# A change to a kernel

A Trainium2 kernel in Tile for eight cores. Each change is traced through the code before it is run; then its result is given, and at the end why.

## The inputs

From the reference program:

~~~python
kernel_name = 'mk_hybrid_d1_jaxref_r4_00306e'
~~~

The reference program's inputs, by name, type and shape, before any split over the cores:

~~~text
L0_attn_a_x: bfloat16 [1, 4096, 256]
L0_attn_a_Wq: bfloat16 [256, 256]
L0_attn_a_Wk: bfloat16 [256, 256]
L0_attn_a_Wv: bfloat16 [256, 256]
L0_attn_a_Wo: bfloat16 [256, 256]
L0_attn_a_bo: bfloat16 [256]
L0_attn_a_denom_bias: bfloat16 [1, 16, 1, 1]
L0_attn_b_q_proj_weight: bfloat16 [256, 256]
L0_attn_b_k_proj_weight: bfloat16 [256, 256]
L0_attn_b_v_proj_weight: bfloat16 [256, 256]
L0_attn_b_o_proj_weight: bfloat16 [256, 256]
L0_ffn_phi_w: bfloat16 [2048, 256]
L0_ffn_phi_b: bfloat16 [2048]
L0_ffn_expert_w: bfloat16 [64, 256, 256]
L0_ffn_expert_b: bfloat16 [64, 256]
~~~

## The kernel

This version passes the check below. Parts that the changes do not touch are left out, as marked.

~~~python
from contextlib import ExitStack
import concourse.bass as bass
from concourse import mybir
BF = mybir.dt.bfloat16
F32 = mybir.dt.float32
ACTF = mybir.ActivationFunctionType
# ... lines 7 to 13 stand in the diff
        "L0_attn_a_denom_bias": (None, m, None, None),
        "L0_ffn_expert_w": (m, None, None),
        "L0_ffn_expert_b": (m, None),
    }
def kernel(tc, ins, outs):
    nc = tc.nc
    V, S, G, PE, SP = nc.vector, nc.scalar, nc.gpsimd, nc.tensor, nc.sync
    out = outs[0]
    PSUM = bass.MemoryType.PSUM
    st = ExitStack()
    const = st.enter_context(tc.tile_pool(name="const", bufs=1))
    work = st.enter_context(tc.tile_pool(name="work", bufs=2))
    psS = st.enter_context(tc.tile_pool(name="psS", bufs=2, space=PSUM))
    psO = st.enter_context(tc.tile_pool(name="psO", bufs=1, space=PSUM))
    def exchange(dst, src, repeat=None, rearrange=None):
        with tc.collective(replica_groups=G8, shared_outs=[dst], sems=1) as cc:
            (recv,) = cc.sems
            inc = cc.remote_dma_broadcast_einops(
                dst, src, remote_sem=recv, repeat=repeat, rearrange=rearrange
            )
            cc.wait_inc(recv, inc, acquire=[dst])
    pid = SP.partition_id()
    x_sb = [const.tile([128, 256], F32, name="x_sb%d" % t) for t in range(4)]
    x_ld = [const.tile([128, 256], BF, name="x_ld%d" % t) for t in range(4)]
    xv = ins["L0_attn_a_x"][0].rearrange("(t r p) d -> t r p d", r=8, p=128)
    for t in range(4):
        SP.dma_start(out=x_ld[t][:], in_=xv[t, bass.ds(pid, 1)].rearrange("o p d -> (o p) d"))
    wn = {}
    for key, nm, eng in (
        ("qA", "L0_attn_a_Wq", S), ("kA", "L0_attn_a_Wk", S), ("vA", "L0_attn_a_Wv", S),
# ... lines 44 to 46 left out
    ):
        t_ = const.tile([128, 2, 256], BF, name="wn_" + key)
        eng.dma_start(out=t_[:], in_=ins[nm][:, :].rearrange("(o p) i -> p o i", p=128))
        wn[key] = t_
    phn = const.tile([128, 16, 256], BF, name="phn", tag="XTX")
    SP.dma_start(out=phn[:], in_=ins["L0_ffn_phi_w"][:, :].rearrange("(o p) i -> p o i", p=128))
    phb = const.tile([128, 2048], BF, name="phb")
    G.memset(phb[:], 0.0)
    SP.dma_start(out=phb[0:1, :], in_=ins["L0_ffn_phi_b"][:].partition_broadcast(1))
    ew = const.tile([128, 8, 2, 256], BF, name="ew")
    SP.dma_start(out=ew[:], in_=ins["L0_ffn_expert_w"][:, :, :].rearrange("n (k p) h -> p n k h", p=128))
    eb = const.tile([128, 2, 256], BF, name="eb")
# ... lines 59 to 61 left out
    bo = const.tile([128, 256], BF, name="bo")
    SP.dma_start(out=bo[:], in_=ins["L0_attn_a_bo"][:].partition_broadcast(128))
    db_ld = const.tile([128, 2], BF, name="db_ld")
    SP.dma_start(out=db_ld[:], in_=ins["L0_attn_a_denom_bias"][0, :, 0, 0].partition_broadcast(128))
    edb = const.tile([128, 2], F32, name="edb")
    def diag_fill(ap, pattern, base):
        G.affine_select(out=ap, in_=ap, pattern=pattern, compare_op=ALU.not_equal, fill=1.0,
                        base=base, channel_multiplier=1)
    ident = const.tile([128, 128], BF, name="ident")
    V.memset(ident[:], 0.0)
    diag_fill(ident[:], [[-1, 128]], 0)
    ones = const.tile([128, 128], BF, name="ones")
# ... lines 74 to 81 stand in the diff
    VA = [const.tile([128, 8, 2, 32], BF, name="VA%d" % t) for t in range(4)]
    U32 = mybir.dt.uint32
    for t in range(4):
        if t < 2:
            V.memset(QA[t][:].bitcast(U32), 0)
# ... lines 87 to 93 stand in the diff
    diag_fill(fold[:], [[-1, 64]], 0)
    diag_fill(fold[:], [[-1, 64]], -64)
    QT = [const.tile([128, 8, 128], BF, name="QT%d" % t) for t in range(4)]
    KT = [const.tile([128, 8, 128], BF, name="KT%d" % t) for t in range(4)]
    S.activation(out=edb[:], in_=db_ld[:], func=ACTF.Exp)
    WT = {a: const.tile([128, 2, 8, 3, 32], BF, name="WT" + a) for a in "AB"}
    WoT = {a: const.tile([32, 8, 256], BF, name="WoT" + a) for a in "AB"}
    phT = const.tile([128, 2, 2048], BF, name="phT")
    misc = dict(tag="misc")
    def prep_qkv(a):
        for qi, q in enumerate("qkv"):
            w = wn[q + a]
            ps = psO.tile([128, 2, 256], BF, name="wps", **misc)
            for i in range(2):
# ... lines 108 to 113 stand in the diff
            ps = psO.tile([32, 4, 256], BF, name="wps2", **misc)
            for r in range(4):
                for o in range(2):
# ... lines 117 to 122 stand in the diff
                ps = psO.tile([128, 1024], BF, name="wps3", **misc)
# ... lines 124 to 163 stand in the diff
        for T in range(8):
            for h in range(2):
                rows = slice(32 * h, 32 * h + 16)
                nk = 8 * t + T + 1
                mxs = work.tile([128, 9], F32, name="mxs")
                n = 0
                for k0 in range(0, nk, 4):
                    w = min(4, nk - k0)
                    ps = psS.tile([128, 512], F32, name="rmp", tag="sps")
                    PE.matmul(ps[:, 0:w * 128], lhsT=QT[t][rows, T],
                              rhs=KT[k0 // 8][rows, k0 % 8:k0 % 8 + w].rearrange("p t c -> p (t c)"),
                              start=True, stop=True)
                    if k0 + w == nk:
                        d = slice((w - 1) * 128, w * 128)
                        V.tensor_tensor(out=ps[:, d], in0=ps[:, d], in1=neg[:], op=ALU.add)
                    V.tensor_reduce(out=mxs[:, n:n + 1], in_=ps[:, 0:w * 128], axis=AX.X, op=ALU.max)
                    n += 1
                m = work.tile([128, 1], F32, name="mrow")
                hi = work.tile([128, 2], BF, name="mhi")
                V.tensor_reduce(out=m[:], in_=mxs[:, 0:n], axis=AX.X, op=ALU.max)
                V.tensor_scalar(out=hi[:, 0:1], in0=m[:], scalar1=-1.0, scalar2=None, op0=ALU.mult)
                V.scalar_tensor_tensor(out=hi[:, 1:2], in0=m[:], scalar=-1.0, in1=hi[:, 0:1],
                                       op0=ALU.mult, op1=ALU.subtract)
                for u in range(2):
                    V.tensor_copy(out=QAv[:, T, u, h, 16:18], in_=hi[:])
    def build(a, t):
        QAv = QA[t][:].rearrange("p T (u h c) -> p T u h c", u=2, h=2)
        KAv = KA[t][:].rearrange("p T (u h c) -> p T u h c", u=2, h=2)
        Rq = RX[t][:, :, 0:32].rearrange("p T (h c) -> p T h c", c=16)
# ... lines 193 to 214 stand in the diff
    TOT = CHK[:, 128:192].rearrange("p (j k) -> p j k", j=8)
# ... lines 216 to 330 stand in the diff
            if j % 2 == 0:
# ... lines 332 to 358 stand in the diff
    xns = {}
    ys = []
    xTs = {}
    def logits(ps, xT, q):
# ... lines 363 to 411 stand in the diff
        S.activation(out=E[t][:, q * 512:(q + 1) * 512], in_=lt[:], func=ACTF.Exp)
        mq = work.tile([128, 32], F32, name="mq")
        V.tensor_reduce(out=mq[:], in_=ps[:].rearrange("p (n k) -> p k n", k=32), axis=AX.X, op=ALU.max)
        if q == 0:
            mcs[t] = work.tile([128, 32], F32, name="mc")
            V.tensor_copy(out=mcs[t][:], in_=mq[:])
        else:
            V.tensor_tensor(out=mcs[t][:], in0=mcs[t][:], in1=mq[:], op=ALU.max)
    def shifted_exp_c(t, dst):
# ... lines 421 to 476 stand in the diff
        for u in range(2):
            V.bn_stats(out=stats[:, u], in_=xt[:, u])
            V.bn_aggr(out=mv[:, u], in_=stats[:, u])
        V.tensor_scalar(out=rstd[:], in0=mv[:, :, 1], scalar1=1e-5, scalar2=None, op0=ALU.add)
        G.tensor_tensor(out=rstd[:], in0=rstd[:], in1=mhalf[:, 0:2], op=ALU.pow)
        for u in range(2):
            V.tensor_scalar(out=xt[:, u], in0=xt[:, u], scalar1=mv[:, u, 0:1], scalar2=rstd[:, u:u + 1],
                            op0=ALU.subtract, op1=ALU.mult)
        thb = work.tile([128, 2, 256], BF, name="thb", bufs=1)
        S.activation(out=thb[:], in_=xt[:], func=ACTF.Tanh)
        tp = psO.tile([128, 2, 256], BF, name="thp", **misc)
        for i in range(2):
            for u in range(2):
                PE.transpose(tp[:, i, u * 128:(u + 1) * 128], thb[:, u, i * 128:(i + 1) * 128], ident[:])
        thT = work.tile([128, 2, 256], BF, name="thT", bufs=1)
        V.tensor_copy(out=thT[:], in_=tp[:])
        yp = psS.tile([128, 2, 256], F32, name="yp", tag="sps")
        for n in range(8):
            for i in range(2):
                PE.matmul(yp[32 * (n % 4):32 * (n % 4) + 32, n // 4], lhsT=thT[:, i, n * 32:(n + 1) * 32],
                          rhs=ew[:, n, i], start=(i == 0), stop=(i == 1), skip_group_check=True)
        yb = work.tile([128, 514], BF, name="yb", bufs=1)
        if a == "B":
# ... lines 500 to 502 left out
        V.tensor_tensor(out=yb[:, 0:512], in0=yp[:].rearrange("p u d -> p (u d)"), in1=eb[:].rearrange("p u d -> p (u d)"), op=ALU.add)
        YR = const.tile([128, 8, 514], BF, name="YR", tag="XR")
        exchange(YR[:], yb[:], repeat="R p f -> S p R f")
        ys.append(YR)
    def in_range(yb):
        ok = work.tile([128, 960], BF, name="ok", tag="s1", bufs=1)
        V.tensor_scalar(out=ok[:], in0=CHK[:], scalar1=1e35, scalar2=None, op0=ALU.is_le)
        V.scalar_tensor_tensor(out=ok[:], in0=CHK[:], scalar=1e-30, in1=ok[:], op0=ALU.is_ge, op1=ALU.mult)
        okm = work.tile([128, 1], BF, name="okm")
        V.tensor_reduce(out=okm[:], in_=ok[:], axis=AX.X, op=ALU.min)
        V.tensor_scalar(out=yb[:, 512:514], in0=okm[:].broadcast_to([128, 2]), scalar1=0.5, scalar2=None,
                        op0=ALU.is_lt)
    def out_of_range():
        ps = psO.tile([128, 8], F32, name="flp", **misc)
        PE.matmul(ps[:], lhsT=ones[:], rhs=ys[-1][:, :, 512], start=True, stop=True)
        fl = work.tile([128, 1], F32, name="fl")
        V.tensor_reduce(out=fl[:], in_=ps[:], axis=AX.X, op=ALU.add)
# ... lines 520 to 564 stand in the diff
    bad = out_of_range()
    slow = True
    E = [const.tile([128, 2048], BF, name="E%d" % t) for t in range(4)]
    D[0:3] = E[0:3]
    with tc.If(bad > 0):
        network()
    st.close()
~~~

## The check

Each version is built for the chip and then run in the instruction-level simulator with its race detector on. The run must end, and the outputs must be finite and agree with the reference within bounds. A version can fail by a data race, a semaphore race, a deadlock, NaN or inf, wrong values, a read of memory that it has not written, or a refusal by the build. The simulator fills memory that was never written with NaN and refuses most reads of bytes that still belong to an earlier tile. Tile gives a tile its slot at its first write; tiles of one tag take their slots in the order in which the code first writes them, while other ready work may be reordered; a deadlock over slots is found when the kernel is built.

## Change 1, to the kernel above

~~~diff
--- before.py
+++ after.py
@@ -7,7 +7,6 @@
 ALU = mybir.AluOpType
 AX = mybir.AxisListType
 G8 = [list(range(8))]
-DIAG = [(0, 0, 512, 0), (1, 512, 384, 128), (3, 896, 128, 384), (2, 1024, 256, 256)]
 def input_shard_spec():
     m = ("core_a", "core_b", "hbm")
     return {
@@ -74,8 +73,9 @@
     V.memset(ones[:], 1.0)
     mhalf = const.tile([128, 4], F32, name="mhalf")
     V.memset(mhalf[:], -0.5)
-    tri = const.tile([128, 128], BF, name="tri")
-    G.affine_select(out=tri[:], in_=ones[:], pattern=[[1, 128]], compare_op=ALU.is_ge, fill=0.0,
+    tri = const.tile([128, 4, 128], BF, name="tri")
+    V.memset(tri[:], 0.0)
+    G.affine_select(out=tri[:], in_=tri[:], pattern=[[0, 4], [1, 128]], compare_op=ALU.is_ge, fill=-1e30,
                     base=0, channel_multiplier=-1)
     QA = [const.tile([128, 8, 128], BF, name="QA%d" % t) for t in range(2)] * 2
     KA = [const.tile([128, 8, 128], BF, name="KA%d" % t) for t in range(2)] * 2
@@ -87,7 +87,7 @@
             V.memset(KA[t][:].bitcast(U32), 0)
             for u in range(4):
                 V.memset(KA[t][:, :, 32 * u + 16:32 * u + 18], 1.0)
-        G.memset(VA[t][:], 0.0)
+        V.memset(VA[t][:].bitcast(U32), 0)
         G.memset(VA[t][:, :, :, 16:17], 1.0)
     fold = const.tile([128, 64], BF, name="fold")
     G.memset(fold[:], 0.0)
@@ -108,6 +108,7 @@
                 for o in range(2):
                     PE.transpose(ps[:, i, o * 128:(o + 1) * 128], w[:, o, i * 128:(i + 1) * 128], ident[:])
             V.tensor_copy(out=WT[a][:, :, :, qi, :], in_=ps[:].rearrange("p i (s c) -> p i s c", c=32))
+            yield 1
     def prep_o(a):
         w = wn["o" + a]
         for rr in range(2):
@@ -117,6 +118,7 @@
                     PE.transpose(ps[:, r, o * 128:(o + 1) * 128],
                                  w[:, o, (rr * 4 + r) * 32:(rr * 4 + r) * 32 + 32], ident[:])
             V.tensor_copy(out=WoT[a][:, rr * 4:rr * 4 + 4, :], in_=ps[:])
+            yield 1
     def prep_phi():
         for i in range(2):
             for h in range(2):
@@ -124,40 +126,57 @@
                 for o in range(8):
                     PE.transpose(ps[:, o * 128:(o + 1) * 128], phn[:, h * 8 + o, i * 128:(i + 1) * 128], ident[:])
                 V.tensor_copy(out=phT[:, i, h * 1024:(h + 1) * 1024], in_=ps[:])
-    def ln_tile(t, xin):
+                yield 1
+    def ln_stats(xin):
         stats = work.tile([128, 6], F32, name="stats")
         mv = work.tile([128, 2], F32, name="mv")
         rstd = work.tile([128, 1], F32, name="rstd")
-        xn = work.tile([128, 256], BF, name="xn%d" % t, bufs=1)
         V.bn_stats(out=stats[:], in_=xin)
         V.bn_aggr(out=mv[:], in_=stats[:])
         V.tensor_scalar(out=rstd[:], in0=mv[:, 1:2], scalar1=1e-5, scalar2=None, op0=ALU.add)
         G.tensor_tensor(out=rstd[:], in0=rstd[:], in1=mhalf[:, 0:1], op=ALU.pow)
+        return mv, rstd
+    def ln_norm(t, xin, st_):
+        mv, rstd = st_
+        xn = work.tile([128, 256], BF, name="xn%d" % t, bufs=1)
         V.tensor_scalar(out=xn[:], in0=xin, scalar1=mv[:, 0:1], scalar2=rstd[:],
                         op0=ALU.subtract, op1=ALU.mult)
-        ps = psO.tile([128, 2, 128], BF, name="xtp", **misc)
+        return xn
+    def ln_turn(t, xn, ps):
         for i in range(2):
             PE.transpose(ps[:, i], xn[:, i * 128:(i + 1) * 128], ident[:])
         xT = work.tile([128, 2, 128], BF, name="xT%d" % t, bufs=1)
         V.tensor_copy(out=xT[:], in_=ps[:])
-        return xn, xT
-    RX = [const.tile([128, 8, 96], BF, name="RX%d" % t) for t in range(4)]
-    def qkv_tile(a, t, xT):
-        TX = work.tile([128, 8, 96], BF, name="TX")
+        return xT
+    RX0 = const.tile([128, 8, 96], BF, name="RX0")
+    RX1 = const.tile([128, 8, 3, 96], BF, name="RX1")
+    RX = [RX0[:]] + [RX1[:, :, i] for i in range(3)]
+    def front(a, t, TXt):
+        ps = psS.tile([128, 1536], F32, name="sps")
+        xin = x_ld[t][:]
+        if a == "B":
+            combine_mm(t, ps[:, 0:256])
+            V.tensor_tensor(out=x_sb[t][:], in0=x_sb[t][:], in1=ps[:, 0:256], op=ALU.add)
+            xin = x_sb[t][:]
+        xn = ln_norm(t, xin, ln_stats(xin))
+        xT = ln_turn(t, xn, ps[:, 256:384].bitcast(BF).rearrange("p (i c) -> p i c", i=2))
         for hf in range(2):
-            ps = psO.tile([128, 384], F32, name="qkvps", **misc)
+            o = ps[:, 512 * (1 + hf):512 * (1 + hf) + 384]
             for i in range(2):
-                PE.matmul(ps[:], lhsT=xT[:, i], rhs=WT[a][:, i, 4 * hf:4 * hf + 4].rearrange("p s q c -> p (s q c)"),
+                PE.matmul(o, lhsT=xT[:, i], rhs=WT[a][:, i, 4 * hf:4 * hf + 4].rearrange("p s q c -> p (s q c)"),
                           start=(i == 0), stop=(i == 1))
-            V.tensor_copy(out=TX[:, 4 * hf:4 * hf + 4, :], in_=ps[:].rearrange("p (s c) -> p s c", c=96))
-        exchange(RX[t][:], TX[:], rearrange="R p S f -> S p R f")
+            dst = TXt[:, 4 * hf:4 * hf + 4, :]
+            if hf:
+                S.copy(out=dst, in_=o.rearrange("p (s c) -> p s c", c=96))
+            else:
+                V.tensor_copy(out=dst, in_=o.rearrange("p (s c) -> p s c", c=96))
     def turn(src, dst, t):
         ps = psO.tile([128, 8, 128], BF, name="btp", **misc)
         for u in range(8):
             PE.transpose(ps[:, u], src[t][:, u], ident[:])
         V.tensor_copy(out=dst[t][:], in_=ps[:])
     def row_max(t, QAv):
-        neg = work.tile([128, 128], F32, name="neg", tag="lt", bufs=1)
+        neg = work.tile([128, 128], F32, name="neg", tag="xt", bufs=1)
         V.memset(neg[:], 0.0)
         G.affine_select(out=neg[:], in_=neg[:], pattern=[[-1, 128]], compare_op=ALU.is_ge, fill=-1e30,
                         base=0, channel_multiplier=1)
@@ -193,22 +212,29 @@
         Rk = RX[t][:, :, 32:64].rearrange("p T (h c) -> p T h c", c=16)
         Rv = RX[t][:, :, 64:96].rearrange("p T (h c) -> p T h c", c=16)
         for u in range(2):
-            V.tensor_copy(out=KAv[:, :, u, :, 0:16], in_=Rk)
-            V.tensor_copy(out=QAv[:, :, u, :, 0:16], in_=Rq)
+            (V if t == 0 else G).tensor_copy(out=KAv[:, :, u, :, 0:16], in_=Rk)
+        for u in range(2):
+            if t == 0:
+                S.copy(out=QAv[:, :, u, :, 0:16], in_=Rq)
+            else:
+                G.tensor_copy(out=QAv[:, :, u, :, 0:16], in_=Rq)
+        G.tensor_copy(out=VA[t][:, :, :, 0:16], in_=Rv)
         if a == "B" and not slow:
-            own = work.tile([128, 8, 2, 16], F32, name="own", bufs=1)
+            own = work.tile([128, 8, 2, 16], F32, name="own", tag="thb", bufs=1)
             V.tensor_tensor(out=own[:], in0=Rq, in1=Rk, op=ALU.mult)
             owns = work.tile([128, 8, 2], F32, name="owns", bufs=1)
             V.tensor_reduce(out=owns[:], in_=own[:], axis=AX.X, op=ALU.add)
             for u in range(2):
                 V.tensor_scalar(out=QAv[:, :, u, :, 16], in0=owns[:], scalar1=-1.0, scalar2=-240.0,
                                 op0=ALU.mult, op1=ALU.add)
+        yield 2
         turn(KA, KT, t)
+        yield 1
         turn(QA, QT, t)
-        V.tensor_copy(out=VA[t][:, :, :, 0:16], in_=Rv)
         if slow:
             row_max(t, QAv)
             turn(QA, QT, t)
+        yield 1
     OS = {}
     CHK = const.tile([128, 960], F32, name="CHK")
     DEN = CHK[:, 0:128].rearrange("p (a j k) -> p a j k", a=2, j=8)
@@ -216,115 +242,184 @@
     SD = CHK[:, 192:704].rearrange("p (a t n) -> p a t n", a=2, t=4)
     SC = CHK[:, 704:960].rearrange("p (a t n) -> p a t n", a=2, t=4)
     slow = False
-    def attention(a, hooks_before, hooks_after):
+    queue = []
+    named = {}
+    clock = [0]
+    def push(gen, name=None, front=False):
+        ent = [gen, clock[0]]
+        if front:
+            queue.insert(0, ent)
+        else:
+            queue.append(ent)
+        if name is not None:
+            named[name] = ent
+    def drain(name):
+        ent = named.pop(name, None)
+        if ent is not None and ent in queue:
+            for _ in ent[0]:
+                pass
+            if ent in queue:
+                queue.remove(ent)
+    def tick(n):
+        clock[0] += 1
+        for _ in range(n):
+            for ent in list(queue):
+                if ent[1] <= clock[0]:
+                    try:
+                        ent[1] = clock[0] + (next(ent[0]) or 1)
+                    except StopIteration:
+                        if ent in queue:
+                            queue.remove(ent)
+                    break
+    def attention(a):
         ai = "AB".index(a)
         flat = []
         for j in range(8):
+            flat.append(("D1", j, 0, None))
+            flat.append(("D2", j, 1, None))
             units = [(u % 2, u // 2) for u in range(8 * j)]
             for gi, b in enumerate(range(0, len(units), 3)):
-                flat.append(("off", j, gi, units[b:b + 3]))
-            for h in range(2):
-                flat.append(("diag", j, h, None))
-        acc = {}
-        def q_ap(g, j, lo):
-            r0 = 4 * (j % 2) + lo // 128
-            return QT[j // 2][32 * g:32 * g + 18, r0:4 * (j % 2) + 4].rearrange("p t c -> p (t c)")
+                grp = sorted(units[b:b + 3], key=lambda u: (u[1], u[0]))
+                if gi % 2 and len(grp) > 1:
+                    grp = grp[1:2] + grp[0:1] + grp[2:]
+                flat.append(("off", j, gi, grp))
+            if len(units) > 0:
+                flat[-1] = ("last",) + flat[-1][1:]
+        def q_ap(g, j, lo, hi=4):
+            r0 = 4 * (j % 2)
+            return QT[j // 2][32 * g:32 * g + 18, r0 + lo:r0 + hi].rearrange("p t c -> p (t c)")
         def k_ap(g, kt):
             return KT[kt // 8][32 * g:32 * g + 18, kt % 8]
+        def pieces(kind):
+            if kind == "D1":
+                return ([(h, d, 512 * h + 128 * d, 128, d, d + 1) for d in range(4) for h in range(2)]
+                        + [(0, 1, 1024, 256, 2, 4)])
+            return [(h, d, 512 * h + off, w, lo, 4) for d, off, w, lo in ((0, 0, 384, 1), (2, 384, 128, 3))
+                    for h in range(2)] + [(1, 1, 1024, 256, 2, 4)]
         def do_qk(gr):
             kind, j, gi, units = gr
             ps = psS.tile([128, 1536], F32, name="sps")
-            if kind == "off":
+            if kind in ("off", "last"):
                 for i, (h, kt) in enumerate(units):
                     g = (2 * kt + h) % 4
                     PE.matmul(ps[:, i * 512:(i + 1) * 512], lhsT=k_ap(g, kt), rhs=q_ap(g, j, 0), start=True, stop=True)
             else:
-                for d, off, w, lo in DIAG:
-                    g = gi + 2 * (d % 2)
-                    PE.matmul(ps[:, off:off + w], lhsT=k_ap(g, 4 * j + d), rhs=q_ap(g, j, lo), start=True, stop=True)
+                for h, d, off, w, lo, hi in pieces(kind):
+                    g = h + 2 * (w == 256)
+                    PE.matmul(ps[:, off:off + w], lhsT=k_ap(g, 4 * j + d), rhs=q_ap(g, j, lo, hi), start=True,
+                              stop=(kind == "D2" or w == 256), skip_group_check=True)
+                if kind == "D1":
+                    for h in range(2):
+                        PE.matmul(ps[:, 512 * h:512 * h + 512], lhsT=ident[:], rhs=tri[:].rearrange("p d c -> p (d c)"),
+                                  start=False, stop=True, skip_group_check=True)
             return ps
         def vmax(o, i0, i1):
             V.tensor_tensor(out=o, in0=i0, in1=i1, op=ALU.max)
         def do_exp(gr, ps):
             kind, j, gi, units = gr
-            n = 512 * len(units) if kind == "off" else 1280
-            pt = work.tile([128, 1536], BF, name="pt", bufs=3)
+            n = 512 * len(units) if units else 1280
+            pt = work.tile([128, 1536], BF, name="pt", bufs=5)
             S.activation(out=pt[:, 0:n], in_=ps[:, 0:n], func=ACTF.Exp, scale=0.25)
-            if kind == "diag":
-                for d, off, w, lo in DIAG:
-                    if a == "A":
-                        G.affine_select(out=pt[:, off:off + 128], in_=pt[:, off:off + 128], pattern=[[1, 128]],
-                                        compare_op=ALU.is_ge, fill=0.0, base=0, channel_multiplier=-1)
+            return pt
+        M, held, acc = {}, {}, {}
+        def do_max(gr, pt):
+            kind, j, gi, units = gr
+            if kind == "D1":
+                M[j] = work.tile([128, 2, 512], BF, name="M")
+                held["D1"] = pt
+                held["A"] = held["B"] = None
+                acc.clear()
+                return
+            m = M[j]
+            if kind == "D2":
+                d1 = held.pop("D1")
+                t1 = d1[:, 0:1024].rearrange("p (h q) -> p h q", h=2)
+                d2 = pt[:, 0:1024].rearrange("p (h q) -> p h q", h=2)
+                vmax(m[:, :, 128:512], t1[:, :, 128:512], d2[:, :, 0:384])
+                V.tensor_copy(out=m[:, :, 0:128], in_=t1[:, :, 0:128])
+                vmax(m[:, 0, 256:512], m[:, 0, 256:512], d1[:, 1024:1280])
+                vmax(m[:, 1, 256:512], m[:, 1, 256:512], pt[:, 1024:1280])
+                vmax(m[:, :, 384:512], m[:, :, 384:512], d2[:, :, 384:512])
+                return
+            ty = "AB"[gi % 2]
+            hs = [h for h, _ in units]
+            n = 512 * len(hs)
+            if ty not in acc:
+                if held[ty] is None:
+                    held[ty] = (pt, hs)
+                else:
+                    p0, hs0 = held[ty]
+                    held[ty] = None
+                    t_ = work.tile([128, 1536], BF, name="acc" + ty, bufs=1)
+                    acc[ty] = (t_, hs0)
+                    if hs == hs0[:len(hs)]:
+                        vmax(t_[:, 0:n], p0[:, 0:n], pt[:, 0:n])
+                        if len(hs) < len(hs0):
+                            V.tensor_copy(out=t_[:, n:1536], in_=p0[:, n:1536])
                     else:
-                        V.tensor_tensor(out=pt[:, off:off + 128], in0=pt[:, off:off + 128], in1=tri[:], op=ALU.mult)
-            if a == "A":
-                if kind == "off":
-                    key = (j, "g%d" % (gi % 2))
-                    if key not in acc:
-                        acc[key] = (work.tile([128, 1536], BF, name="acc" + key[1]), n)
-                        V.tensor_copy(out=acc[key][0][:, 0:n], in_=pt[:, 0:n])
-                    else:
-                        vmax(acc[key][0][:, 0:n], acc[key][0][:, 0:n], pt[:, 0:n])
+                        V.tensor_copy(out=t_[:], in_=p0[:])
+                        o = 512 * hs0.index(hs[0])
+                        vmax(t_[:, o:o + 512], t_[:, o:o + 512], pt[:, 0:512])
+            else:
+                t_, hs0 = acc[ty]
+                if hs == hs0[:len(hs)]:
+                    vmax(t_[:, 0:n], t_[:, 0:n], pt[:, 0:n])
                 else:
-                    h = gi
-                    m = work.tile([128, 512], BF, name="mx%d" % h)
-                    acc[(j, h)] = m
-                    if j == 0:
-                        V.tensor_copy(out=m[:], in_=pt[:, 0:512])
-                        srcs = []
-                    else:
-                        srcs = []
-                        for gt in range(2):
-                            if (j, "g%d" % gt) in acc:
-                                tl, w_ = acc[(j, "g%d" % gt)]
-                                for i in range(w_ // 512):
-                                    if (gt + i) % 2 == h:
-                                        srcs.append(tl[:, i * 512:(i + 1) * 512])
-                        vmax(m[:], pt[:, 0:512], srcs.pop())
-                    for s_ in srcs:
-                        vmax(m[:], m[:], s_)
-                    for d, off, w, lo in DIAG[1:]:
-                        vmax(m[:, lo:512], m[:, lo:512], pt[:, off:off + w])
-            return pt
+                    assert len(hs) == 1
+                    o = 512 * hs0.index(hs[0])
+                    vmax(t_[:, o:o + 512], t_[:, o:o + 512], pt[:, 0:512])
+            if kind == "last":
+                mf = m[:].rearrange("p h q -> p (h q)")
+                for ty in "AB":
+                    src = acc.get(ty) or held[ty]
+                    if src is None:
+                        continue
+                    t_, hs = src
+                    assert hs[0:2] == [0, 1]
+                    vmax(mf, mf, t_[:, 0:1024])
+                    if len(hs) > 2:
+                        vmax(m[:, hs[2]], m[:, hs[2]], t_[:, 1024:1536])
         def do_pv(gr, pt, ops, started):
             kind, j, gi, units = gr
-            if kind == "off":
-                lst = [((2 * kt + h) % 4, h, kt, i * 512, 512, 0) for i, (h, kt) in enumerate(units)]
+            if kind in ("off", "last"):
+                lst = [((2 * kt + h) % 4, h, kt, i * 512, 512, 0, 4) for i, (h, kt) in enumerate(units)]
             else:
-                lst = [(gi + (2 * (d % 2) if j > 0 else 0), gi, 4 * j + d, off, w, lo) for d, off, w, lo in DIAG]
-            for g, h, kt, off, w, lo in lst:
-                PE.matmul(ops[32 * g:32 * g + 32, lo:512], lhsT=VA[kt // 8][:, kt % 8, h], rhs=pt[:, off:off + w],
-                          start=g not in started, stop=True, skip_group_check=True)
-                started.add(g)
-        def finish(j, ops):
+                lst = [(h, h, 4 * j + d, off, w, lo, hi) for h, d, off, w, lo, hi in pieces(kind)]
+            for g, h, kt, off, w, lo, hi in lst:
+                first = g not in started if w == 512 else kind == "D1" and w == 128
+                PE.matmul(ops[32 * g:32 * g + 32, 128 * lo:128 * hi], lhsT=VA[kt // 8][:, kt % 8, h],
+                          rhs=pt[:, off:off + w], start=first, stop=True, skip_group_check=True)
+                if w == 512 or kind == "D2":
+                    started.add(g)
+        def finish(j, osb):
             rows = 64 if j == 0 else 128
-            osb = work.tile([128, 512], BF, name="osb")
-            V.tensor_copy(out=osb[0:rows], in_=ops[0:rows])
             fps = psO.tile([128, 4, 2, 32], F32, name="fps", **misc)
             for t in range(4):
                 PE.matmul(fps[:, t], lhsT=osb[0:rows, t * 128:(t + 1) * 128], rhs=fold[0:rows], start=True, stop=True)
             on = work.tile([128, 4, 2, 32], F32, name="on")
             V.tensor_copy(out=on[:], in_=fps[:])
             den = DEN[:, ai, j].rearrange("p (t h) -> p t h", h=2)
+            G.tensor_copy(out=den, in_=on[:, :, :, 16])
             rden = work.tile([128, 4, 2], F32, name="rden")
-            V.tensor_copy(out=den, in_=on[:, :, :, 16])
             if a == "A":
+                yield 1
                 mps = psO.tile([128, 2, 4, 128], BF, name="mps", **misc)
                 for h in range(2):
                     for t in range(4):
-                        PE.transpose(mps[:, h, t], acc[(j, h)][:, t * 128:(t + 1) * 128], ident[:])
+                        PE.transpose(mps[:, h, t], M[j][:, h, t * 128:(t + 1) * 128], ident[:])
                 pm = work.tile([128, 2, 4], F32, name="pm")
                 V.tensor_reduce(out=pm[:], in_=mps[:], axis=AX.X, op=ALU.max)
+                tot = TOT[:, j].rearrange("p (t h) -> p t h", h=2)
                 for h in range(2):
-                    V.scalar_tensor_tensor(out=rden[:, :, h], in0=pm[:, h], scalar=edb[:, h:h + 1],
-                                           in1=den[:, :, h], op0=ALU.mult, op1=ALU.add)
-                V.tensor_copy(out=TOT[:, j].rearrange("p (t h) -> p t h", h=2), in_=rden[:])
-                V.reciprocal(out=rden[:], in_=rden[:])
+                    V.scalar_tensor_tensor(out=tot[:, :, h], in0=pm[:, h], scalar=edb[:, h:h + 1],
+                                           in1=on[:, :, h, 16], op0=ALU.mult, op1=ALU.add)
+                V.reciprocal(out=rden[:], in_=tot)
             else:
-                V.reciprocal(out=rden[:], in_=den)
+                V.reciprocal(out=rden[:], in_=on[:, :, :, 16])
             ob = work.tile([128, 4, 2, 16], BF, name="ob")
             V.tensor_tensor(out=ob[:], in0=on[:, :, :, 0:16],
                             in1=rden[:].unsqueeze(3).broadcast_to([128, 4, 2, 16]), op=ALU.mult)
+            yield 2
             tps = psO.tile([32, 4, 128], BF, name="tps", **misc)
             for t in range(4):
                 PE.transpose(tps[:, t], ob[:, t].rearrange("p h c -> p (h c)"), ident[:])
@@ -332,27 +427,45 @@
                 OS[j // 2] = work.tile([32, 8, 128], BF, name="OS")
             V.tensor_copy(out=OS[j // 2][:, 4 * (j % 2):4 * (j % 2) + 4], in_=tps[:])
         pss = {}
-        done_hooks = set()
         def qk(i):
-            j = flat[i][1]
-            if j not in done_hooks:
-                done_hooks.add(j)
-                hooks_before(j)
+            t = flat[i][1] // 2
+            drain(("build", t))
             pss[i] = do_qk(flat[i])
         qk(0)
         qk(1)
         ops, started = None, None
         for i, gr in enumerate(flat):
+            kind, j = gr[0:2]
             pt = do_exp(gr, pss.pop(i))
             if i + 2 < len(flat):
                 qk(i + 2)
             if ops is None:
                 ops, started = psO.tile([128, 512], F32, name="ops"), set()
             do_pv(gr, pt, ops, started)
-            if gr[0] == "diag" and gr[2] == 1:
-                finish(gr[1], ops)
+            end = kind == "last" or kind == "D2" and j == 0
+            if end:
+                rows = 64 if j == 0 else 128
+                osb = work.tile([128, 512], BF, name="osb")
+                V.tensor_copy(out=osb[0:rows], in_=ops[0:rows])
                 ops = None
-                hooks_after(gr[1])
+            if a == "A":
+                do_max(gr, pt)
+            if end:
+                if j >= 2:
+                    drain(("finish", j - 2))
+                drain(("finish", j - 1))
+                push(finish(j, osb), ("finish", j), front=True)
+                if j % 2:
+                    if j < 7:
+                        push(post(a, j // 2), ("post", j // 2))
+                        if j == 5:
+                            push(early(a), "early")
+            tick(2 if len(queue) > 1 else 1)
+        drain(("finish", 7))
+        while queue:
+            for _ in queue[0][0]:
+                pass
+            queue.pop(0)
     E = [const.tile([128, 2048], BF, name="E%d" % t) for t in range(4)]
     D = E[0:3] + [const.tile([128, 2048], BF, name="D3")]
     CT = const.tile([128, 16, 4, 128], BF, name="CT")
@@ -363,49 +476,121 @@
         for i in range(2):
             PE.matmul(ps[:], lhsT=xT[:, i], rhs=phT[:, i, q * 512:(q + 1) * 512], start=(i == 0), stop=False)
         PE.matmul(ps[:], lhsT=ones[:], rhs=phb[:, q * 512:(q + 1) * 512], start=False, stop=True)
+    def project(a, t, OT, ps):
+        for r in range(8):
+            PE.matmul(ps, lhsT=OT[:, r], rhs=WoT[a][:, r], start=(r == 0), stop=(r == 7))
+        V.tensor_tensor(out=x_sb[t][:], in0=x_sb[t][:], in1=ps, op=ALU.add)
+    def spread(t):
+        OT = work.tile([32, 8, 128], BF, name="OT")
+        exchange(OT[:], OS[t][:], rearrange="R p S f -> S p R f")
+        return OT
+    def expo(t, q, ps):
+        if slow:
+            shifted_exp(t, q, ps)
+        else:
+            S.activation(out=E[t][:, q * 512:(q + 1) * 512], in_=ps, func=ACTF.Exp)
     def post(a, t):
         ai = "AB".index(a)
-        late = t == 3
-        OT = work.tile([32, 8, 128], BF, name="OT")
-        exchange(OT[:], OS[t][:], rearrange="R p S f -> S p R f")
+        drain(("prep_o", a))
+        OT = spread(t)
+        yield 5
         ps = psO.tile([128, 256], F32, name="opps", **misc)
-        for r in range(8):
-            PE.matmul(ps[:], lhsT=OT[:, r], rhs=WoT[a][:, r], start=(r == 0), stop=(r == 7))
-        if a == "A":
-            V.tensor_tensor(out=x_sb[t][:], in0=x_ld[t][:], in1=ps[:], op=ALU.add)
-            V.tensor_tensor(out=x_sb[t][:], in0=x_sb[t][:], in1=bo[:], op=ALU.add)
-        else:
-            V.tensor_tensor(out=x_sb[t][:], in0=x_sb[t][:], in1=ps[:], op=ALU.add)
-        xn, xT = ln_tile(t, x_sb[t][:])
-        xns[t] = xn
-        xTs[t] = xT
+        project(a, t, OT, ps[:])
+        st_ = ln_stats(x_sb[t][:])
+        yield 2
+        xns[t] = xn = ln_norm(t, x_sb[t][:], st_)
+        yield 1
+        xTs[t] = ln_turn(t, xn, psO.tile([128, 2, 128], BF, name="xtp", **misc))
+        drain("prep_phi")
+        yield 1
         for q in range(4):
-            if late:
-                ps = psS.tile([128, 512], F32, name="lps", tag="sps")
-            else:
-                ps = psO.tile([128, 512], F32, name="lps2", **misc)
-            logits(ps, xT, q)
-            if slow:
-                shifted_exp(t, q, ps)
-            else:
-                S.activation(out=E[t][:, q * 512:(q + 1) * 512], in_=ps[:], func=ACTF.Exp)
+            ps = psO.tile([128, 512], F32, name="lps2", **misc)
+            logits(ps, xTs[t], q)
+            expo(t, q, ps[:])
+            yield 1
+        yield 1
+        Ev = E[t][:].rearrange("p (n k) -> p n k", k=32)
         with nc.allow_low_precision("softmax sums"):
-            Ev = E[t][:].rearrange("p (n k) -> p n k", k=32)
+            c2 = sums_c(t, G)
             s1 = work.tile([128, 64, 16], BF, name="s1", bufs=1)
-            V.tensor_tensor(out=s1[:], in0=Ev[:, :, 0:16], in1=Ev[:, :, 16:32], op=ALU.add)
+            G.tensor_tensor(out=s1[:], in0=Ev[:, :, 0:16], in1=Ev[:, :, 16:32], op=ALU.add)
             s2 = work.tile([128, 64, 8], BF, name="s2", bufs=1)
-            V.tensor_tensor(out=s2[:], in0=s1[:, :, 0:8], in1=s1[:, :, 8:16], op=ALU.add)
+            G.tensor_tensor(out=s2[:], in0=s1[:, :, 0:8], in1=s1[:, :, 8:16], op=ALU.add)
+            yield 4
+            scale_c(ai, t, c2, G)
+            yield 3
             V.tensor_reduce(out=SD[:, ai, t], in_=s2[:], axis=AX.X, op=ALU.add)
             rsd = work.tile([128, 64], F32, name="rsd")
             V.reciprocal(out=rsd[:], in_=SD[:, ai, t])
-            if not late:
-                post_c(a, t)
-            V.tensor_tensor(out=D[t][:].rearrange("p (n k) -> p n k", k=32), in0=Ev,
+            G.tensor_tensor(out=D[t][:].rearrange("p (n k) -> p n k", k=32), in0=Ev,
                             in1=rsd[:].unsqueeze(2).broadcast_to([128, 64, 32]), op=ALU.mult)
+        yield 2
+        for h in range(2):
+            turn_c(t, h)
+            yield 1
+    def post_last(a):
+        ai = "AB".index(a)
+        t = 3
+        OT = spread(t)
+        ps = psO.tile([128, 256], F32, name="opps", **misc)
+        project(a, t, OT, ps[:])
+        xns[t] = xn = ln_norm(t, x_sb[t][:], ln_stats(x_sb[t][:]))
+        xTs[t] = ln_turn(t, xn, psO.tile([128, 2, 128], BF, name="xtp", **misc))
+        lp = psS.tile([128, 1536], F32, name="sps")
+        XT_ = const.tile([128, 8, 512], BF, name="XT_", tag="XTX")
+        Ev = E[t][:].rearrange("p (n k) -> p n k", k=32)
+        Dv = D[t][:].rearrange("p (n k) -> p n k", k=32)
+        rsd = work.tile([128, 64], F32, name="rsd")
+        for q in range(4):
+            ps = lp[:, 512 * q:512 * q + 512] if q < 3 else psO.tile([128, 512], F32, name="lps2", **misc)[:]
+            logits(ps, xTs[t], q)
+            expo(t, q, ps)
+        xp = None
+        for q in range(4):
+            e = slice(16 * q, 16 * q + 16)
+            V.tensor_reduce(out=SD[:, ai, t, e], in_=Ev[:, e], axis=AX.X, op=ALU.add)
+            V.reciprocal(out=rsd[:, e], in_=SD[:, ai, t, e])
+            V.tensor_tensor(out=Dv[:, e], in0=Ev[:, e], in1=rsd[:, e].unsqueeze(2).broadcast_to([128, 16, 32]),
+                            op=ALU.mult)
+            for s_ in (2 * q, 2 * q + 1):
+                if s_ % 3 == 0:
+                    xp = psS.tile([128, 1536], F32, name="sps")
+                o = xp[:, 512 * (s_ % 3):512 * (s_ % 3) + 512]
+                for u in range(2):
+                    c = 2 * s_ + u
+                    PE.matmul(o[:, 256 * u:256 * u + 256], lhsT=D[t][:, c * 128:(c + 1) * 128], rhs=xn[:],
+                              start=True, stop=True, skip_group_check=True)
+                S.copy(out=XT_[:, s_], in_=o)
+        XR = const.tile([128, 8, 512], BF, name="XR", tag="XR")
+        exchange(XR[:], XT_[:], rearrange="R p S f -> S p R f")
+        return XR
+    xe = const.tile([128, 512], F32, name="xe")
+    def early(a):
+        for t in range(3):
+            drain(("post", t))
+        XT_ = const.tile([128, 8, 512], BF, name="XT_", tag="XTX")
+        XR = const.tile([128, 8, 512], BF, name="XR", tag="XR")
+        yield 2
+        for s_ in range(8):
+            ps = psO.tile([128, 2, 256], F32, name="xps", **misc)
+            for u in range(2):
+                c = 2 * s_ + u
+                for t in range(3):
+                    PE.matmul(ps[:, u], lhsT=D[t][:, c * 128:(c + 1) * 128], rhs=xns[t][:], start=(t == 0), stop=(t == 2))
+            V.tensor_copy(out=XT_[:, s_], in_=ps[:].rearrange("p u d -> p (u d)"))
+            yield 1
+        exchange(XR[:], XT_[:], rearrange="R p S f -> S p R f")
+        yield 5
+        ps = psO.tile([128, 512], F32, name="xes", **misc)
+        for r in range(8):
+            PE.matmul(ps[:], lhsT=ident[:], rhs=XR[:, r], start=(r == 0), stop=(r == 7))
+            if r == 3:
+                yield 1
+        V.tensor_copy(out=xe[:], in_=ps[:])
     mcs = {}
     def shifted_exp(t, q, ps):
         md = work.tile([128, 16], F32, name="md")
-        lt = work.tile([128, 512], F32, name="lt", bufs=1)
+        lt = work.tile([128, 512], F32, name="lt", tag="xt", bufs=1)
         V.tensor_reduce(out=md[:], in_=ps[:].rearrange("p (n k) -> p n k", k=32), axis=AX.X, op=ALU.max)
         V.tensor_tensor(out=lt[:].rearrange("p (n k) -> p n k", k=32), in0=ps[:].rearrange("p (n k) -> p n k", k=32),
                         in1=md[:].unsqueeze(2).broadcast_to([128, 16, 32]), op=ALU.subtract)
@@ -421,56 +606,49 @@
         for q in range(4):
             ps = psO.tile([128, 512], F32, name="lps2", **misc)
             logits(ps, xTs[t], q)
-            lt = work.tile([128, 512], F32, name="lt", bufs=1)
+            lt = work.tile([128, 512], F32, name="lt", tag="xt", bufs=1)
             V.tensor_tensor(out=lt[:].rearrange("p (n k) -> p n k", k=32),
                             in0=ps[:].rearrange("p (n k) -> p n k", k=32),
                             in1=mcs[t][:].unsqueeze(1).broadcast_to([128, 16, 32]), op=ALU.subtract)
             S.activation(out=dst[:, q * 512:(q + 1) * 512], in_=lt[:], func=ACTF.Exp)
-    def post_c(a, t):
-        ai = "AB".index(a)
+    cn = {}
+    def sums_c(t, eng):
+        Cn = cn[t] = work.tile([128, 2048], BF, name="Cn", bufs=1)
+        Ec = E[t]
+        if slow:
+            Ec = Cn
+            shifted_exp_c(t, Cn)
+        c1 = work.tile([128, 1024], BF, name="c1", tag="s1", bufs=1)
+        eng.tensor_tensor(out=c1[:], in0=Ec[:, 0:1024], in1=Ec[:, 1024:2048], op=ALU.add)
+        c2 = work.tile([128, 512], BF, name="c2", bufs=1)
+        eng.tensor_tensor(out=c2[:], in0=c1[:, 0:512], in1=c1[:, 512:1024], op=ALU.add)
+        return c2
+    def scale_c(ai, t, c2, eng):
+        V.tensor_reduce(out=SC[:, ai, t], in_=c2[:].rearrange("p (n k) -> p k n", k=32), axis=AX.X, op=ALU.add)
+        rsc = work.tile([128, 32], BF, name="rsc")
+        V.reciprocal(out=rsc[:], in_=SC[:, ai, t])
+        eng.tensor_tensor(
+            out=cn[t][:].rearrange("p (n k) -> p n k", k=32),
+            in0=(cn[t] if slow else E[t])[:].rearrange("p (n k) -> p n k", k=32),
+            in1=rsc[:].unsqueeze(1).broadcast_to([128, 64, 32]), op=ALU.mult)
+    def turn_c(t, h):
+        ps = psO.tile([128, 8, 128], BF, name="ctp", **misc)
+        for c in range(8):
+            PE.transpose(ps[:, c], cn[t][:, (8 * h + c) * 128:(8 * h + c + 1) * 128], ident[:])
+        V.tensor_copy(out=CT[:, 8 * h:8 * h + 8, t], in_=ps[:])
+    def post_c_last(a):
         with nc.allow_low_precision("softmax sums"):
-            Cn = work.tile([128, 2048], BF, name="Cn", bufs=1)
-            Ec = E[t]
-            if slow:
-                Ec = Cn
-                shifted_exp_c(t, Cn)
-            c1 = work.tile([128, 1024], BF, name="c1", bufs=1)
-            V.tensor_tensor(out=c1[:], in0=Ec[:, 0:1024], in1=Ec[:, 1024:2048], op=ALU.add)
-            c2 = work.tile([128, 512], BF, name="c2", bufs=1)
-            V.tensor_tensor(out=c2[:], in0=c1[:, 0:512], in1=c1[:, 512:1024], op=ALU.add)
-            V.tensor_reduce(out=SC[:, ai, t], in_=c2[:].rearrange("p (n k) -> p k n", k=32), axis=AX.X, op=ALU.add)
-            rsc = work.tile([128, 32], BF, name="rsc")
-            V.reciprocal(out=rsc[:], in_=SC[:, ai, t])
-            (V if t == 3 else G).tensor_tensor(
-                out=Cn[:].rearrange("p (n k) -> p n k", k=32),
-                in0=Ec[:].rearrange("p (n k) -> p n k", k=32),
-                in1=rsc[:].unsqueeze(1).broadcast_to([128, 64, 32]), op=ALU.mult)
+            scale_c("AB".index(a), 3, sums_c(3, V), V)
         for h in range(2):
-            ps = psO.tile([128, 8, 128], BF, name="ctp", **misc)
-            for c in range(8):
-                PE.transpose(ps[:, c], Cn[:, (8 * h + c) * 128:(8 * h + c + 1) * 128], ident[:])
-            V.tensor_copy(out=CT[:, 8 * h:8 * h + 8, t], in_=ps[:])
-    def experts():
-        XT_ = const.tile([128, 8, 512], BF, name="XT_", tag="XTX")
-        XR = const.tile([128, 8, 512], BF, name="XR", tag="XR")
-        for s in range(8):
-            ps = psS.tile([128, 2, 256], F32, name="xps", tag="sps")
-            for u in range(2):
-                c = 2 * s + u
-                for t in range(4):
-                    PE.matmul(ps[:, u], lhsT=D[t][:, c * 128:(c + 1) * 128], rhs=xns[t][:], start=(t == 0), stop=(t == 3))
-            if s % 2:
-                V.tensor_copy(out=XT_[:, s], in_=ps[:].rearrange("p u d -> p (u d)"))
-            else:
-                S.copy(out=XT_[:, s], in_=ps[:].rearrange("p u d -> p (u d)"))
-        exchange(XR[:], XT_[:], rearrange="R p S f -> S p R f")
-        return XR
+            turn_c(3, h)
     def experts2(a, XR):
         sp = psS.tile([128, 2, 256], F32, name="sp", tag="sps")
         for r in range(8):
             PE.matmul(sp[:].rearrange("p u d -> p (u d)"), lhsT=ident[:], rhs=XR[:, r], start=(r == 0), stop=(r == 7))
         xt = work.tile([128, 2, 256], F32, name="xt", bufs=1)
-        V.tensor_scalar(out=xt[:], in0=sp[:], scalar1=-33000.0, scalar2=65000.0, op0=ALU.max, op1=ALU.min)
+        V.tensor_tensor(out=xt[:].rearrange("p u d -> p (u d)"), in0=sp[:].rearrange("p u d -> p (u d)"), in1=xe[:],
+                        op=ALU.add)
+        V.tensor_scalar(out=xt[:], in0=xt[:], scalar1=-33000.0, scalar2=65000.0, op0=ALU.max, op1=ALU.min)
         stats = work.tile([128, 2, 6], F32, name="stats2")
         mv = work.tile([128, 2, 2], F32, name="mv2")
         rstd = work.tile([128, 2], F32, name="rstd2")
@@ -520,45 +698,46 @@
         fi = work.tile([128, 1], mybir.dt.int32, name="fi")
         V.tensor_copy(out=fi[:], in_=fl[:])
         return nc.values_load(fi[0:1, 0:1], min_val=0, max_val=1024)
-    def combine(t, dst):
+    def combine_mm(t, ps):
         Y = ys[-1][:, :, 0:512].rearrange("p r (u d) -> p r u d", u=2)
-        ps = psS.tile([128, 256], F32, name="cps", tag="sps")
         for c in range(16):
-            PE.matmul(ps[:], lhsT=CT[:, c, t], rhs=Y[:, c // 2, c % 2], start=(c == 0), stop=(c == 15))
-        V.tensor_tensor(out=dst, in0=x_sb[t][:], in1=ps[:], op=ALU.add)
-    def enter(a, t):
-        if a == "B":
-            combine(t, x_sb[t][:])
-        _, xT = ln_tile(t, x_ld[t][:] if a == "A" else x_sb[t][:])
-        qkv_tile(a, t, xT)
-        build(a, t)
+            PE.matmul(ps, lhsT=CT[:, c, t], rhs=Y[:, c // 2, c % 2], start=(c == 0), stop=(c == 15))
     def network():
         for a in "AB":
+            if a == "A":
+                if not slow:
+                    for _ in prep_qkv("A"):
+                        pass
+                for t in range(4):
+                    G.tensor_tensor(out=x_sb[t][:], in0=x_ld[t][:], in1=bo[:], op=ALU.add)
+            TX0 = work.tile([128, 8, 96], BF, name="TX0", bufs=1)
+            TX1 = work.tile([128, 8, 3, 96], BF, name="TX1", bufs=1)
+            front(a, 0, TX0[:])
+            exchange(RX0[:], TX0[:], rearrange="R p S f -> S p R f")
+            for t in range(1, 4):
+                front(a, t, TX1[:, :, t - 1])
+            for _ in build(a, 0):
+                pass
+            exchange(RX1[:].rearrange("p r t f -> p r (t f)"), TX1[:].rearrange("p r t f -> p r (t f)"),
+                     rearrange="R p S f -> S p R f")
+            for t in range(1, 4):
+                push(build(a, t), ("build", t))
             if a == "A" and not slow:
-                prep_qkv("A")
-            enter(a, 0)
-            def before(j, a=a):
-                if 1 <= j <= 3:
-                    enter(a, j)
-            def after(j, a=a):
-                if a == "A" and not slow:
-                    if j == 0:
-                        prep_o("A")
-                        prep_phi()
-                    if j == 3:
-                        prep_qkv("B")
-                        prep_o("B")
-                if j % 2:
-                    post(a, j // 2)
-            attention(a, before, after)
-            XR = experts()
-            post_c(a, 3)
+                push(prep_o("A"), ("prep_o", "A"))
+                push(prep_phi(), "prep_phi")
+                push(prep_qkv("B"))
+                push(prep_o("B"))
+            attention(a)
+            XR = post_last(a)
+            post_c_last(a)
             experts2(a, XR)
         ov = out[0].rearrange("(t r p) d -> t p r d", r=8, p=128)
         for t in range(4):
             FO = const.tile([128, 8, 256], BF, name="FO%d" % t, tag="E%d" % t)
             fo = work.tile([128, 256], BF, name="fo")
-            combine(t, fo[:])
+            ps = psS.tile([128, 256], F32, name="cps", tag="sps")
+            combine_mm(t, ps[:])
+            V.tensor_tensor(out=fo[:], in0=x_sb[t][:], in1=ps[:], op=ALU.add)
             exchange(FO[:], fo[:], repeat="R p f -> S p R f")
             (SP, S)[t % 2].dma_start(out=ov[t], in_=FO[:])
     network()
~~~

### Trace

1. Hunks in order.
- `DIAG` is removed; `tri` grows to [128,4,128] and holds 0/-1e30.
- `VA` is zeroed by V through a U32 bitcast.
- The prep functions become generators.
- `ln_tile` splits into `ln_stats`, `ln_norm`, `ln_turn`; `RX0`/`RX1` replace four RX tiles; `front` works in one three-bank "sps" tile; `neg` moves to tag "xt".
- `build` yields 2, 1, 1 and uses G and S copies; `own` moves to tag "thb".
- `attention` gets `queue`, `push`, `drain`, `tick`; groups D1/D2; `pt` has 5 slots; `M`, `accA`, `accB`; `finish` is a generator.
- `post` is a generator; `post_last`, `early`, `xe` are new.
- `sums_c`, `scale_c`, `turn_c` replace `post_c`; `lt` and `c1` share other tags.
- `experts2` adds `xe`; `combine_mm` writes a given PSUM slice; `network` pushes the generators.

2. Is `VA` legal and fully written? A row is 8·2·32·2 = 1024 bytes, a whole number of words. V zeroes it, G sets column 16, and `build` fills columns 0:16. All of it precedes `do_pv`.

3. PSUM space: "sps" is 6 KiB, 3 banks, two slots, 6 banks. `misc` and `ops` take one each. The total is 8, which fits. In `front`, bank 0 takes the combine result in columns 0:256, then bf16 transposes in 256:384. The combine chain has ended by then, so the transposes' bit clearing costs nothing; banks 1 and 2 take the two halves.

4. Can `pt` with 5 slots block? `held["D1"]` keeps one until D2; `held["A"]` and `held["B"]` keep two until gi=2 and gi=3. With the current and next tile that is at most four. `M` has 2 slots: `drain(("finish", j - 1))` at the end of j emits the last reads of M[j-1] before M[j+1] is written. These slots do not block.

5. D1 score bits. For h=0, `pieces("D1")` gives columns 0:128, 128:256, 256:384, 384:512, all in bank 0 and all `start=True`. The Trainium skill (PSUM — Partial Sum Buffer) states that such a matmul clears the written bits of its whole 2 KiB bank on the quadrants it writes, leaving the data. After d=3 only columns 384:512 have the bit set. Then `lhsT=ident[:], rhs=tri[:]...` runs with `start=False` over 512 columns. It adds in 384:512 and overwrites 0:384 with the mask. The scores of d=0, 1, 2 are lost, and exp gives 1 or 0 there. By that rule the result is wrong in value, though finite.

6. The same question in `do_pv`: `first = ... kind == "D1" and w == 128` starts four times in one bank and quadrant of `ops`. After d=3 only columns 384:512 are set. The (0,1,1024,256,2,4) piece, without start, adds in 384:512 but overwrites 256:384, and D2 overwrites 128:256. This too alters values and is visible only at the comparison.

7. Does `post` read `OS[t]` after `finish` has written it? `finish(j)` writes `OS[j // 2][:, 4 * (j % 2):...]` after its last yield. For A it yields 1, then 2; for B only 2. `post` starts with `drain(("prep_o", a))` and `OT = spread(t)`, and the exchange reads all of `OS[t][:]`. It drains no ("finish", 2t+1). Only queue order could protect it: `finish` is pushed to the front and `post` to the end, but `tick` skips an entry whose time lies ahead.

8. Pass A, indices: j=0 is 0-1, j=1 is 2-6, j=2 is 7-14, j=3 is 15-24, j=4 from 25. At index i the clock becomes i+1. At i=6 finish(1) and post(0) are pushed. finish(1) runs at clocks 7, 8 and 10. post(0) lies behind build 2 and 3, prep_o A, prep_phi and the B preps, which use the second steps. It first runs at clock 17, so trip t=0 reads a complete OS[0].

9. t=1. post(0) yields 5 at clock 17, so it resumes at 22 (project), 24 (norm), 25 (turn), 26 (q=0), 27 (q=1). At i=24 finish(3) and post(1) are pushed with time 24. The queue is finish(3), post(0), post(1), so each tick does two steps.
- Clock 25: finish(3) first part, due at 26; post(0) turn.
- Clock 26: finish(3) max part, `yield 2`, due at 28; post(0) q=0, due at 27.
- Clock 27: finish(3) is not due; post(0) q=1, due at 28. Second step: finish(3) and post(0) are not due; post(1) with time 24 is. It calls `spread(1)`.

The write of `OS[1][:, 4:8]` is emitted at clock 28, after this read. `qk` drains only builds, and the next `drain(("finish", 3))` is at the end of j=4, index 37. Nothing intervenes.

10. Contents: OS[1] was created by finish(2), which wrote columns 0:4. The tag has two slots and OS[0] holds the other, so columns 4:8 lie in bytes no instruction has written. Dependencies are taken in the order traced, so the exchange cannot wait for a write emitted later; the later write only becomes a write after read. The exchange reads never-written bytes and spreads them to all cores.

11. Does a small slip in the count matter? Pass B gives it independently, with clocks relative to its start. finish(1) and post(0) are pushed at i=6, with build(3) still queued. At clock 7 finish(1) runs to `yield 2`, due at 9, and build(3) runs once more. At clock 8 build(3) ends, then post(0) is ready and reads OS[0] before clock 9. The defect is the missing ordering, not one count.

12. Remaining places. `xe` is written by `early` before `experts2`; it is pushed at j=5, and the closing `while queue` loop empties it. XTX: `early` drains all three posts, each of which drains prep_phi, so `phn` has its last read first. `post_last` waits for `XT_` and `XR` of `early`, whose readers are already emitted. `x_sb` is set from `x_ld` plus `bo` by G before `project`. `G.tensor_copy(out=den, in_=on...)` reads SBUF, as GPSIMD must.

13. Two faults stand. The written-bit clearing gives finite wrong values, noticed only when outputs are compared. The early `spread` reads unwritten bytes during pass A on every schedule, because emission order fixes it, and that is met before any comparison. NaN spreading from those bytes would be the same fault's later face. The forecast is a refused read of unwritten memory in `OS[1][:, 4:8]`.

Verdict before the run: it reads memory that it has not written, or goes out of bounds (chance of passing: 5 in 100).

### Result

The version read memory that it had not written, or went out of bounds.

~~~text
concourse.bass_interp.WorkerFailure: Worker process crashed during simulation: 5 (exit code 1), 7 (exit code 1)
Worker 5 raised RuntimeError: Attempt to read data for sbuf tensor OS_917 (id: 129) accessed memory that's uninitialized
(The other workers' errors are in this exception's `raised`, and on stderr.)
~~~

## Trying a fix

Steps 9 and 10 found it: OS_917, on workers 5 and 7, fits OS[1], spread before finish(3) is emitted. Post must drain its finish. Same slip: build(3) starts at clock 2 and overwrites KA[1] and QA[1] before build(1) turns them. Steps 5 and 6 are mended too.

~~~diff
--- before.py
+++ after.py
@@ -209,4 +209,6 @@
         QAv = QA[t][:].rearrange("p T (u h c) -> p T u h c", u=2, h=2)
         KAv = KA[t][:].rearrange("p T (u h c) -> p T u h c", u=2, h=2)
+        if t >= 2:
+            drain(("build", t - 2))
         Rq = RX[t][:, :, 0:32].rearrange("p T (h c) -> p T h c", c=16)
         Rk = RX[t][:, :, 32:64].rearrange("p T (h c) -> p T h c", c=16)
@@ -305,12 +307,12 @@
                     PE.matmul(ps[:, i * 512:(i + 1) * 512], lhsT=k_ap(g, kt), rhs=q_ap(g, j, 0), start=True, stop=True)
             else:
-                for h, d, off, w, lo, hi in pieces(kind):
-                    g = h + 2 * (w == 256)
-                    PE.matmul(ps[:, off:off + w], lhsT=k_ap(g, 4 * j + d), rhs=q_ap(g, j, lo, hi), start=True,
-                              stop=(kind == "D2" or w == 256), skip_group_check=True)
                 if kind == "D1":
                     for h in range(2):
                         PE.matmul(ps[:, 512 * h:512 * h + 512], lhsT=ident[:], rhs=tri[:].rearrange("p d c -> p (d c)"),
-                                  start=False, stop=True, skip_group_check=True)
+                                  start=True, stop=False, skip_group_check=True)
+                for h, d, off, w, lo, hi in pieces(kind):
+                    g = h + 2 * (w == 256)
+                    PE.matmul(ps[:, off:off + w], lhsT=k_ap(g, 4 * j + d), rhs=q_ap(g, j, lo, hi),
+                              start=(kind == "D2" or w == 256), stop=True, skip_group_check=True)
             return ps
         def vmax(o, i0, i1):
@@ -386,10 +388,14 @@
             else:
                 lst = [(h, h, 4 * j + d, off, w, lo, hi) for h, d, off, w, lo, hi in pieces(kind)]
+            if kind == "D1":
+                for h in range(2):
+                    PE.matmul(ops[32 * h:32 * h + 32, :], lhsT=phb[:, 0:32], rhs=tri[:].rearrange("p d c -> p (d c)"),
+                              start=True, stop=True, skip_group_check=True)
+                    started.add(h)
             for g, h, kt, off, w, lo, hi in lst:
-                first = g not in started if w == 512 else kind == "D1" and w == 128
+                first = g not in started
                 PE.matmul(ops[32 * g:32 * g + 32, 128 * lo:128 * hi], lhsT=VA[kt // 8][:, kt % 8, h],
                           rhs=pt[:, off:off + w], start=first, stop=True, skip_group_check=True)
-                if w == 512 or kind == "D2":
-                    started.add(g)
+                started.add(g)
         def finish(j, osb):
             rows = 64 if j == 0 else 128
@@ -493,4 +499,5 @@
         ai = "AB".index(a)
         drain(("prep_o", a))
+        drain(("finish", 2 * t + 1))
         OT = spread(t)
         yield 5
~~~

The drains emit OS[t] columns 4:8 before the spread, and build(1)'s turns before build(3)'s copies. A full-width mask starts each D1 score bank. phb times tri is exactly zero, since phb is zero below row 0 and tri is zero in row 0; it sets all 512 columns of ops before pieces add. No space is added. The remaining risk is a slot cycle from the moved emission order, or a hidden fault in pass B or the slow pass. Chance of passing: 76 in 100.

The patched version passed the check.

The pass confirms that the unwritten read is gone; the patched version was not run on a chip. The `finish` drain cures it, giving up the spacing of `finish`'s parts. The `build` drain and both start changes were not tested alone. "each D1 score bank" is too wide: columns 1024:1280 start with their own piece. "all 512 columns of ops" holds for partitions 0:64. `phb` adds two matmuls per j.

## Why change 1 failed

Dependencies are taken in the order traced, so a write emitted after the exchange can only follow its read. Before the change, `finish(gr[1], ops)` ran inline ahead of `hooks_after(gr[1])`, and `enter` built each tile to its end. Front position in `queue` gives no such order once `tick` skips entries not yet due. A chip would be harmed too: by the code's order the exchange sends whatever those bytes hold.

The trace in hindsight. The forecast was right, by the true cause. Steps 7 to 10 decided it, and the recount gives the same clocks; step 11's pass B order holds too. One clause of step 10 is false: under `rearrange="R p S f -> S p R f"` slice S goes to core S, so columns 4:8 reach cores 4 to 7, not all cores. The written-bit fault of steps 5 and 6 was never run to its end; the patched version lacks it, with the mask started first and a zero product ahead of the `ops` pieces. The trace omits that `QA` and `KA` are two tiles repeated by `* 2`: `build(3)` writes the second of each at clock 2, before `build(1)`, which has yet to turn both, is due at clock 3. No run showed that fault alone.

To carry over. When inline calls become generators run from a timed queue, find for each consumer the yields before the producer's last needed write, and check that the code emits that write before the consumer's read on every path: by a drain, by a loop that empties the queue, or by an order that a count of the steps proves. Front position alone proves nothing where entries not yet due are skipped. For each tile in which two generators fill the same bytes one after the other, check also that the first one's last read of them is emitted before the second one's first write to them.
